# A change to a kernel

A Trainium2 kernel in raw Bass. Each change is traced through the code before it is run; then its result is given, and at the end why.

## The inputs

From the reference program:

~~~python
kernel_name = 'mk_recurrent_d2_jaxref_r8_86a2d3'
~~~

The reference program's inputs, by name, type and shape:

~~~text
L0_attn_x: float32 [8, 512, 128]
L0_attn_ln_w: float32 [4, 128]
L0_attn_ln_b: float32 [4, 128]
L0_attn_log_dt: float32 [4, 128]
L0_attn_A_re_log: float32 [4, 128, 32]
L0_attn_A_im: float32 [4, 128, 32]
L0_attn_C_re: float32 [4, 128, 32]
L0_attn_C_im: float32 [4, 128, 32]
L0_attn_D_skip: float32 [4, 128]
L0_attn_W_out: float32 [4, 256, 128]
L0_attn_b_out: float32 [4, 256]
L0_ffn_weight_fp8: float32 [128, 128]
L0_ffn_bias: float32 [128]
L0_ffn_input_scale: float32 [1]
L0_ffn_weight_scale: float32 [1]
L1_attn_time_decay: float32 [128, 1]
L1_attn_time_first: float32 [128, 1]
L1_attn_time_mix: float32 [1, 1, 128]
L1_attn_Wk: float32 [128, 128]
L1_attn_Wv: float32 [128, 128]
L1_attn_Wr: float32 [128, 128]
L1_attn_Wo: float32 [128, 128]
L1_ffn_gate_w: float32 [8, 128]
L1_ffn_shared_gate: float32 [256, 128]
L1_ffn_shared_up: float32 [256, 128]
L1_ffn_shared_down: float32 [128, 256]
L1_ffn_r_gate: float32 [8, 256, 128]
L1_ffn_r_up: float32 [8, 256, 128]
L1_ffn_r_down: float32 [8, 128, 256]
~~~

## The kernel

This version passes the check below. Parts that the changes do not touch are left out, as marked.

~~~python
from contextlib import ExitStack
import numpy as np
import concourse.bass as bass
from concourse import mybir
P = 128
ARENA = 30656
B, T, H = 8, 512, 128
C = T // P
NL, NM = 4, 32
NSMALL, NBIG = 32, 16
NPOW = NSMALL + NBIG
QH = 16
NQ = H // QH
# ... lines 14 to 19 stand in the diff
LN2_HI = 0.693145751953125
LN2_LO = float(np.log(2) - 0.693145751953125)
# ... lines 22 to 25 left out
AX = mybir.AxisListType.X
F32, BF16, I32, U32 = mybir.dt.float32, mybir.dt.bfloat16, mybir.dt.int32, mybir.dt.uint32
def ds(i, n=1):
    return bass.ds(i, n)
def build(nc, d):
    with ExitStack() as ctx:
        def sb(name, shape, dt=F32):
            return ctx.enter_context(nc.sbuf_tensor(name, shape, dt))
        def pb(name, shape):
            return ctx.enter_context(nc.psum_tensor(name, shape, F32))
        def sem(name):
            return ctx.enter_context(nc.semaphore(name))
        const = sb("const", [P, CW])
        ident = sb("ident", [P, P])
        spectra = sb("spectra", [P, NL, C, NK, H])
# ... lines 41 to 51 left out
        routed = sb("routed", [P, E * (2 * F + 2 * H)])
# ... lines 53 to 59 left out
        strict = const[:, 12 * P + T:12 * P + T + P]
        class Carve:
            def __init__(self, at):
                self.at = at
            def __call__(self, *shape):
                n = int(np.prod(shape))
                v = arena[:, self.at:self.at + n]
                self.at += n
                assert self.at <= ARENA
                if len(shape) == 1:
                    return v
                names = [chr(97 + i) for i in range(len(shape))]
                return v.rearrange(f"p ({' '.join(names)}) -> p {' '.join(names)}",
                                   **dict(zip(names, shape)))
        cut = Carve(0)
# ... lines 75 to 87 left out
        iota = cut(NPOW)
# ... lines 89 to 100 left out
        cut = Carve(0)
# ... lines 102 to 117 left out
        idle = sb("idle", [P, 4])
        assert cut.at <= kgen_end
        tmps, at = [None], 0
        for dist in range(1, C):
            n = (C - dist) * H
            tmps.append(tmp[:, at:at + NK * n].rearrange("p (k n) -> p k n", k=NK))
# ... lines 124 to 142 stand in the diff
        ek = cut(T)
        kv = cut(T)
# ... lines 145 to 150 left out
        tr = cut(T)
        tg = cut(T)
# ... lines 153 to 193 stand in the diff
        wts_in = sem("wts_in")
        x_in_s = sem("x_in_s")
        exps_ready = sem("exps_ready")
        iota_ready = sem("iota_ready")
# ... lines 198 to 235 left out
        glu_tanh = sem("glu_tanh")
# ... lines 237 to 243 stand in the diff
        small_w = sem("small_w")
# ... lines 245 to 249 left out
        xT_ready = sem("xT_ready")
        xm_step = sem("xm_step")
        kvr_psum = sem("kvr_psum")
        kmin_ready = sem("kmin_ready")
# ... lines 254 to 260 stand in the diff
        gu_psum = sem("gu_psum")
# ... lines 262 to 268 left out
        down_psum = sem("down_psum")
# ... lines 270 to 281 stand in the diff
        sil_ready = sem("sil_ready")
        hr_ready = sem("hr_ready")
        hr_turned = sem("hr_turned")
# ... lines 285 to 298 stand in the diff
            u = q % 2
            eng.wait_ge(v_ready, 2 * (q + 1))
            if q >= 2:
                eng.wait_ge(taps_psum, q - 1)
            for l in range(NL):
                rows = slice(NM * l, NM * (l + 1))
                if e is nc.scalar:
                    e.copy(vbd[rows, u, :, l, :], v[rows, u, :, :]).then_inc(done, 1)
# ... lines 307 to 312 left out
        def run_steps(eng, step, rstd0=None):
# ... lines 314 to 326 left out
        def run_batches(eng, batch):
            batch(0, 0)
            batch(1, 1)
            with eng.Fori(1, B // 2 - 1) as i:
                for u in range(2):
                    batch(2 * i + u, u)
            batch(B - 2, 0)
            batch(B - 1, 1)
# ... lines 335 to 347 stand in the diff
            return not isinstance(n, int) or n >= v
        @block.sync
        def _(sp):
            sp.dma_start(raw[:, 1:5, :], d["modes"]).then_inc(modes_in, 16)
            for l in range(NL):
                sp.dma_start(raw[NM * l:NM * (l + 1), 0, :],
                             d["log_dt"][l:l + 1, :].partition_broadcast(NM)).then_inc(modes_in, 16)
            sp.dma_start(const[:, :], d["const"]).then_inc(const_in, 16)
            sp.dma_start(ident[:, :], d["ident"]).then_inc(const_in, 16)
            sp.dma_start(ln_w_rows[:, :, :], d["ln_w"].partition_broadcast(P)).then_inc(rows_in, 16)
            sp.dma_start(d_row, d["d_skip"]).then_inc(rows_in, 16)
            sp.dma_start(cols[:, :], d["cols"]).then_inc(rows_in, 16)
            sp.dma_start(x_in, d["x"]).then_inc(x_in_s, 16)
            sp.dma_start(w_glu[:, :, :], d["w_glu"]).then_inc(wts_in, 16)
            sp.dma_start(biases_raw, d["biases"].partition_broadcast(3)).then_inc(wts_in, 16)
            sp.dma_start(w8[:, :], d["w8"]).then_inc(wts_in, 16)
            sp.dma_start(w_attn[:, :, :], d["w_attn"]).then_inc(wts_in, 16)
            sp.dma_start(w_gate[:, :], d["w_gate"]).then_inc(wts_in, 16)
            sp.dma_start(w_sgu[:, :, :], d["w_sgu"]).then_inc(wts_in, 16)
# ... lines 367 to 387 stand in the diff
            sp.wait_ge(out_s, 16 * B)
        @block.gpsimd
        def _(pool):
            pool.iota(iota[:, 0:NSMALL], pattern=[[1, NSMALL]], base=0, channel_multiplier=0,
# ... lines 392 to 410 stand in the diff
                for j, (lo, n) in enumerate(((0, NSMALL), (NSMALL, NBIG))):
                    pool.tensor_tensor(decay[:, cs, lo:lo + n],
                                       small[:, 1 + j, cs].unsqueeze(2).broadcast_to([P, H // 2, n]),
                                       iota[:, lo:lo + n].unsqueeze(1).broadcast_to([P, H // 2, n]),
# ... lines 415 to 470 left out
            def step(k, first, last):
                if not last:
                    rstd(lstats, lrstd, k + 2, k_par(k))
                if not first:
                    n = k - 2
                    pool.wait_ge(glu_ready, n + 1)
                    hb = h[:, ds(n % B), :, :].squeeze(1) if not isinstance(n, int) else h[:, n % B, :, :]
                    pool.tensor_tensor(hb, hb, prod[:, k_par(k), :, :], ALU.add).then_inc(h_ready, 1)
                if last and k < NL * B:
                    first_residual(k - (NL * B - 2))
                if last and 0 <= k - (NL * B - 1) < 2:
                    rstd(nstats, nrstd, k - (NL * B - 1), (k - (NL * B - 1)) % 2)
            run_steps(pool, step, rstd0=lambda n: rstd(lstats, lrstd, n, n % 2))
            def scaled(n, u):
                pool.wait_ge(mx_tanh, n + 1)
                pool.tensor_tensor(sc[:, u, 1, :], sc[:, u, 0, :], pconst[:, 5, :], ALU.mult).then_inc(sc_ready, 1)
# ... lines 487 to 495 stand in the diff
                    rstd(nstats, nrstd, n + 2, u)
                if follows(n, 1):
# ... lines 498 to 522 stand in the diff
            act.activation(dcol[:, 0:1], cols[:, 5:6], ACT.Exp).then_inc(dcols, 1)
            act.activation(dcol[:, 2:3], cols[:, 6:7], ACT.Exp).then_inc(dcols, 1)
            act.wait_ge(dcols, 1)
            act.activation(dcol[:, 1:2], dcol[:, 0:1], ACT.Exp, scale=-1.0).then_inc(dcols, 1)
            act.wait_ge(decay_ready, 1)
            act.activation(small[:, 9, :], small[:, 3, :], ACT.Sin, scale=TWO_PI).then_inc(small_sin, 1)
            act.activation(small[:, 10, :], small[:, 3, :], ACT.Sin, scale=TWO_PI / 2).then_inc(small_sin, 1)
# ... lines 530 to 599 left out
            def step(k, first, last):
                u = k_par(k)
                if not last or k + 1 < NL * B:
                    make_zn(k + 1, 1 - u)
                if not (isinstance(k, int) and (k < 1 or k > NL * B)):
                    n = k - 1
                    act.wait_ge(y_psum, n + 1)
                    if not (isinstance(n, int) and n < 2):
                        act.wait_ge(glu_psum, n - 1)
                    act.activation(y[:, 1 - u, :], ybank[1 - u][:, :], ACT.Gelu_apprx_tanh).then_inc(y_ready, 1)
                if not first:
                    n = k - 2
                    act.wait_ge(glu_psum, n + 1)
                    if not (isinstance(n, int) and n < 2):
                        act.wait_ge(glu_ready, n - 1)
                    act.activation(th[:, u, :, :],
                                   glbank[:, :, :].rearrange("p a (c o) -> p (a c) o", c=2)[:, :, H:2 * H],
                                   ACT.Tanh, scale=0.5).then_inc(glu_tanh, 1)
            run_steps(act, step)
# ... lines 619 to 632 stand in the diff
                    .then_inc(fo_ready, 1)
                act.wait_ge(attn_psum, n + 1)
                nc.scalar.copy(sa[:, ds(n), :, :].squeeze(1), ybank[1][:, :].rearrange("p (c h) -> p c h", c=C))\
# ... lines 636 to 641 left out
            def second(n, u):
# ... lines 643 to 649 left out
                def gate_tanh(f):
# ... lines 651 to 653 left out
                    act.activation(tg, glbank[:, 0, :], ACT.Tanh, scale=0.5).then_inc(tg_ready, 1)
# ... lines 655 to 659 left out
                if follows(n, 2):
                    norm1(n + 2, u)
                gate_tanh(1)
                if follows(n, 2):
# ... lines 664 to 690 stand in the diff
            for q in range(NQ):
                u = q % 2
                bank = (zbank if u == 0 else glbank)[0:NSMALL, 0:2, :]\
# ... lines 694 to 699 left out
                for c in range(QH):
                    pe.matmul(bank[:, c, :], pow_re[:, u, c, 0:NSMALL], vbd_re[:, u, c, :, :],
                              start=True, stop=False)
                    mm = pe.matmul(bank[:, c, :], pow_im[:, u, c, 0:NSMALL], vbd_im[:, u, c, :, :],
# ... lines 704 to 745 left out
            def step(k, first, last):
# ... lines 747 to 754 left out
                if not (isinstance(k, int) and (k < 1 or k > NL * B)):
# ... lines 756 to 762 left out
                    for c in range(C):
                        for m in range(NK):
                            mm = pe.matmul(ybank[1 - u][:, c * P:(c + 1) * P], acc[:, 1 - u, m, c * H:(c + 1) * H],
                                           inv[:, m, :], start=False, stop=(c == C - 1 and m == NK - 1))
                    mm.then_inc(y_psum, 1)
                if not first:
# ... lines 769 to 776 left out
                    for a in range(2):
                        pe.matmul(glbank[:, a, :], ones3[:, :], bg, start=True, stop=False)
                        for c in range(2):
                            mm = pe.matmul(glbank[:, a, c * 2 * H:(c + 1) * 2 * H],
                                           y[:, u, (2 * a + c) * P:(2 * a + c + 1) * P], wg,
                                           start=False, stop=(c == 1))
                    mm.then_inc(glu_psum, 1)
            run_steps(pe, step)
# ... lines 785 to 791 stand in the diff
            def logits(n, u):
                pe.wait_ge(xT_ready, n + 1)
                for c in range(C):
                    mm = pe.matmul(ybank[0][:, c * E:(c + 1) * E], xT[:, u, c * P:(c + 1) * P], w_gate[:, :],
                                   start=True, stop=True)
                mm.then_inc(logit_psum, 1)
            def kvr(n):
# ... lines 799 to 802 left out
                for m in range(3):
                    mm = pe.matmul(zbank[:, m, :], w_attn[:, m, :], xm, start=True, stop=True)
                mm.then_inc(kvr_psum, 1)
            def outputs(n, u):
# ... lines 807 to 809 left out
                for c in range(C):
                    for f in range(2):
                        mm = pe.matmul(xbank[:, c * H:(c + 1) * H], hs[:, u, f, c * P:(c + 1) * P], w_sd[:, f, :],
                                       start=(f == 0), stop=(f == 1))
                mm.then_inc(down_psum, 1)
                pe.wait_ge(rw_ready, n + 1)
                if at_least(n, 1):
                    pe.wait_ge(sa_ready, n)
                for c in range(C):
# ... lines 819 to 828 stand in the diff
                    if f or at_least(n, 1):
                        pe.wait_ge(ffn_step, 2 * (2 * n + f))
                    for m in range(2):
                        mm = pe.matmul(glbank[:, m, :], w_sgu[:, m, f * P:(f + 1) * P], xT[:, u, :],
                                       start=True, stop=True)
                    mm.then_inc(gu_psum, 1)
                gate_up(0)
                if follows(n, 1):
# ... lines 837 to 842 stand in the diff
                if follows(n, 2):
# ... lines 844 to 893 stand in the diff
            links = [0]
            def link(ins):
                links[0] += 1
                ins.then_inc(dve_chain, 1)
                dve.wait_ge(dve_chain, links[0])
            def tt(o, a, b, op):
                link(dve.tensor_tensor(o, a, b, op))
            def ts(o, a, s1, s2, op0, op1=None):
                link(dve.tensor_scalar(o, a, s1, s2, op0) if op1 is None
                     else dve.tensor_scalar(o, a, s1, s2, op0, op1))
            def stt(o, a, s, b, op0, op1):
                link(dve.scalar_tensor_tensor(out=o, in0=a, scalar=s, in1=b, op0=op0, op1=op1))
# ... lines 906 to 1124 left out
            link(dve.memset(s_num[:, 0:1], 0.0))
            link(dve.memset(s_den[:, 0:1], 0.0))
            def mix(n, u):
                dve.wait_ge(xT_ready, n + 1)
                dve.tensor_scalar(xm, xT[:, u, :], cols[:, 4:5], None, ALU.mult).then_inc(xm_step, 1)
# ... lines 1130 to 1171 stand in the diff
                dve.scalar_tensor_tensor(out=den, in0=ek, scalar=dcol[:, 2:3], in1=s_den[:, 0:T], op0=ALU.mult,
                                         op1=ALU.add).then_inc(wkv_step, 1)
                dve.wait_ge(wkv_step, w + 3)
                dve.scalar_tensor_tensor(out=num, in0=kv, scalar=dcol[:, 2:3], in1=s_num[:, 0:T], op0=ALU.mult,
# ... lines 1176 to 1257 stand in the diff
def constants():
# ... lines 1259 to 1315 left out
~~~

## The check

Each version is built for the chip and then run in the instruction-level simulator with its race detector on. The run must end, and the outputs must be finite and agree with the reference within bounds. A version can fail by a data race, a semaphore race, a deadlock, NaN or inf, wrong values, a read of memory that it has not written, or a refusal by the build. The simulator fills memory that was never written with NaN and refuses most reads of bytes that still belong to an earlier tile.

## Change 1, to the kernel above

~~~diff
--- before.py
+++ after.py
@@ -14,6 +14,8 @@
 NK = 3
 E, F = 8, 256
 NT = 40
+REGION = B * T + P
+XROW = H + 1
 FMAX8 = 448.0
 EPS = 1e-5
 TWO_PI = 6.283185
@@ -124,19 +126,16 @@
             at += NK * n
         stats = sb("stats", [P, 2, C, 6])
         rs = sb("rs", [P, 2, 8, C])
-        pconst = sb("pconst", [P, 6, C])
+        pconst = sb("pconst", [P, 7, C])
         x1 = x_again
         sa = g0
         fo = h
-        xs = spectra[:, :, :, :, :].rearrange("p a b c d -> p (a b c d)")[:, 0:B * T]\
-            .rearrange("p (b c h) -> p b c h", b=B, c=C)
-        l8_flat = spectra[:, :, :, :, :].rearrange("p a b c d -> p (a b c d)")[:, B * T:B * T + B * C * E]
-        l8 = l8_flat.rearrange("p (b c e) -> p b c e", b=B, c=C)
         cut = Carve(q8_at)
         sg = cut(T)
         xn1 = cut(2, C, H)
         xT = cut(2, T)
         xm = cut(T)
+        xs = cut(2, C, XROW)
         moe_at = cut.at
         cut = Carve(3 * B * T)
         kmin = cut(T)
@@ -153,41 +152,49 @@
         sl = cut(T)
         hs = cut(2, 2, T)
         assert cut.at <= q8_at
-        rt = Carve(3 * B * T)(6, B * C * E)
+        tile_tmp = Carve(3 * B * T)(2, NT, E)
         cut = Carve(moe_at)
         sil = cut(2, F)
         h_r = cut(2, F)
         xt_r = cut(2, P)
         hT_r = cut(2, 2 * P)
-        xtok = cut(2, P)
-        ytok = cut(2, P)
-        cut3 = Carve(3 * B * T)
-        gat = cut3(2, C, H)
-        tot = cut3(2, C, H)
-        oh16 = sb("oh16", [P, B * C * E], BF16)
+        xtok = cut(4, XROW)
+        ytok = cut(4, P)
+        gat = Carve(3 * B * T)(B, C, H)
+        assert 4 * B * T <= moe_at
+        lt = sb("lt", [P, C, E])
+        pick = sb("pick", [P, C, E])
+        oh16 = sb("oh16", [P, C * E], BF16)
+        cum16 = sb("cum16", [P, E], BF16)
+        count = sb("count", [P, E])
+        place = sb("place", [P, C, E])
+        region = sb("region", [P, E])
+        id_f = sb("id_f", [P, B * C])
+        ids = sb("ids", [P, 8], U32)
+        blank = sb("blank", [P, XROW])
         strict16 = sb("strict16", [P, P], BF16)
         ones16 = sb("ones16", [P, P], BF16)
         etab = sb("etab", [P, 6, E])
-        mx = sb("mx", [P, B, C])
-        emin = sb("emin", [P, B * C])
+        mx = sb("mx", [P, 2, C])
+        emin = sb("emin", [P, C])
         sc = sb("sc", [P, 2, 2, C])
-        slot_f = sb("slot_f", [P, B * C])
-        slot = sb("slot", [P, B * C], U32)
-        tile_f = rt[:, 5, :].rearrange("p (t e) -> p t e", e=E)
+        slot_f = sb("slot_f", [P, C])
+        slot = sb("slot", [P, 2, C], U32)
         tile_n = sb("tile_n", [P, NT])
+        tile_s = sb("tile_s", [P, NT])
         tile_e = sb("tile_e", [P, NT], I32)
+        tile_row = sb("tile_row", [P, NT], I32)
+        blank_row = sb("blank_row", [P, E], I32)
         iota_e = sb("iota_e", [P, E])
         iota_t = sb("iota_t", [P, NT])
         ones_e = sb("ones_e", [P, E])
-        run_mask = sb("run_mask", [P, E, B * C])
-        zero_tile = sb("zero_tile", [P, H])
         dcol = sb("dcol", [P, 4])
         zbank = pb("zbank", [P, NK, T])
         glbank = pb("glbank", [P, 2, T])
         ybank = [pb("ybank0", [P, T]), pb("ybank1", [P, T])]
         xbank = pb("xbank", [P, T])
-        x_sorted = nc.dram_tensor("x_sorted", [NT * P, H], F32).ap()
-        y_sorted = nc.dram_tensor("y_sorted", [NT * P, H], F32).ap()
+        x_sorted = nc.dram_tensor("x_sorted", [E * REGION + P, XROW], F32).ap()
+        y_routed = nc.dram_tensor("y_routed", [B * T + P, H], F32).ap()
         modes_in = sem("modes_in")
         const_in = sem("const_in")
         rows_in = sem("rows_in")
@@ -237,7 +244,7 @@
         glu_ready = sem("glu_ready")
         h_ready = sem("h_ready")
         zero_ready = sem("zero_ready")
-        zeros_out = sem("zeros_out")
+        blanks_out = sem("blanks_out")
         routed_in = sem("routed_in")
         x_again_in = sem("x_again_in")
         out_s = sem("out_s")
@@ -254,7 +261,7 @@
         ek_ready = sem("ek_ready")
         tr_ready = sem("tr_ready")
         logit_psum = sem("logit_psum")
-        logit_step = sem("logit_step")
+        place_step = sem("place_step")
         mx_tanh = sem("mx_tanh")
         sc_ready = sem("sc_ready")
         xs_ready = sem("xs_ready")
@@ -270,12 +277,13 @@
         fo_ready = sem("fo_ready")
         w_half = sem("w_half")
         route_step = sem("route_step")
-        oh_ready = sem("oh_ready")
+        masks_ready = sem("masks_ready")
         rank_psum = sem("rank_psum")
-        slot_ready = sem("slot_ready")
+        tables_ready = sem("tables_ready")
         pool_consts = sem("pool_consts")
-        scattered = sem("scattered")
-        tiles_in = [sem(f"tiles_in_{u}") for u in range(2)]
+        scattered = [sem(f"scattered_{u}") for u in range(2)]
+        tiles_in = [sem(f"tiles_in_{u}") for u in range(4)]
+        ids_ready = sem("ids_ready")
         tile_turned = sem("tile_turned")
         tile_copied = sem("tile_copied")
         gur_psum = sem("gur_psum")
@@ -285,14 +293,15 @@
         hT_ready = sem("hT_ready")
         y_r_psum = sem("y_r_psum")
         ytok_ready = sem("ytok_ready")
-        stored = [sem(f"stored_{u}") for u in range(2)]
-        gathered = [sem(f"gathered_{u}") for u in range(2)]
+        stored = [sem(f"stored_{u}") for u in range(4)]
+        routed_back = [sem(f"routed_back_{b}") for b in range(B)]
         tot_ready = sem("tot_ready")
         tot_silu = sem("tot_silu")
         final_step = sem("final_step")
         dcols = sem("dcols")
         RSTD = 11
         WKV = 7
+        PLACE = 12
         CONV = 7
         block = ctx.enter_context(nc.Block())
         def vbd_copies(eng, e, q, v, vbd, done):
@@ -335,13 +344,15 @@
         def follows(n, ahead):
             return not isinstance(n, int) or n + ahead < B
         def run_tiles(eng, step):
-            for k in range(6):
-                step(k, k % 2)
-            with eng.Fori(3, NT // 2) as i:
-                for u in range(2):
-                    step(2 * i + u, u)
+            def at(k, u, rounds):
+                step(k, u, lambda back: rounds * 2 + (u - back) // 4)
+            for k in range(8):
+                at(k, k, 0)
+            with eng.Fori(1, NT // 8) as i:
+                for u in range(8):
+                    at(8 * i + u, u, i)
             for k in range(NT, NT + 4):
-                step(k, k % 2)
+                at(k, k - NT, NT // 8)
         def live(k, back):
             return not isinstance(k, int) or 0 <= k - back < NT
         def at_least(n, v):
@@ -367,21 +378,30 @@
             sp.dma_start(w_sd[:, :, :], d["w_sd"]).then_inc(wts_in, 16)
             sp.wait_ge(kgen_idle, 1)
             sp.dma_start(x_again, d["x"]).then_inc(x_again_in, 16)
-            sp.wait_ge(pool_consts, 6)
-            sp.dma_start(x_sorted.rearrange("(t p) h -> p t h", p=P),
-                         zero_tile[:, :].unsqueeze(1).broadcast_to([P, NT, H])).then_inc(zeros_out, 16)
+            sp.wait_ge(pool_consts, 7)
+            sp.dma_start(x_sorted[E * REGION:, :], blank[:, :]).then_inc(blanks_out, 16)
             sp.wait_ge(g0_ready, B)
             sp.dma_start(routed[:, :], d["w_routed"]).then_inc(routed_in, 16)
-            sp.wait_ge(scattered, 16 * B * C)
-            def load(i, u, past):
-                if past:
-                    sp.wait_ge(tile_turned, i - 1)
-                sp.dma_start(xtok[:, u, :], x_sorted[ds(i * P, P), :]).then_inc(tiles_in[u], 16)
+            sp.wait_ge(tables_ready, 3)
+            for e in range(E):
+                row = sp.value_load(blank_row[0:1, e:e + 1], min_val=0, max_val=E * REGION - P)
+                sp.dma_start(x_sorted[ds(row, P), :], blank[:, :]).then_inc(blanks_out, 16)
+            sp.wait_ge(blanks_out, 16 * (E + 1))
             for u in range(2):
-                load(u, u, False)
-            with sp.Fori(1, NT // 2) as i:
-                for u in range(2):
-                    load(2 * i + u, u, True)
+                sp.wait_ge(scattered[u], 16 * C * B // 2)
+            def load(k, u, quarter):
+                if live(k, 0):
+                    row = sp.value_load(tile_row[0:1, ds(k)], min_val=0, max_val=E * REGION)
+                    if at_least(k, 4):
+                        sp.wait_ge(tile_turned, k - 3)
+                        sp.wait_ge(ids_ready, k - 3)
+                    sp.dma_start(xtok[:, u % 4, :], x_sorted[ds(row, P), :]).then_inc(tiles_in[u % 4], 16)
+            run_tiles(sp, load)
+            for u in range(4):
+                sp.wait_ge(stored[u], 16 * NT // 4)
+            for b in range(B):
+                sp.dma_start(gat[:, b, :, :], y_routed[b * T:(b + 1) * T, :].rearrange("(c p) h -> p c h", p=P))\
+                    .then_inc(routed_back[b], 16)
             for b in range(B):
                 sp.wait_ge(final_step, 3 * (b + 1))
                 sp.dma_start(d["out"][:, b, :, :], x1[:, b, :, :]).then_inc(out_s, 16)
@@ -392,19 +412,23 @@
                       allow_small_or_imprecise_dtypes=True).then_inc(iota_ready, 1)
             pool.iota(iota[:, NSMALL:NPOW], pattern=[[1, NBIG]], base=0, channel_multiplier=0,
                       allow_small_or_imprecise_dtypes=True).then_inc(iota_ready, 1)
-            for m, value in enumerate((-0.5, H / 4, H * EPS, H ** 0.5, -0.5 * H ** 0.5, 0.5)):
+            for m, value in enumerate((-0.5, H / 4, H * EPS, H ** 0.5, -0.5 * H ** 0.5, 0.5, 1.0)):
                 pool.memset(pconst[:, m, :], value).then_inc(iota_ready, 1)
             pool.memset(vbd_re, 0.0).then_inc(iota_ready, 1)
-            pool.memset(zero_tile[:, :], 0.0).then_inc(pool_consts, 1)
+            pool.memset(blank[:, 0:H], 0.0).then_inc(pool_consts, 1)
+            pool.iota(blank[:, H:XROW], pattern=[[1, 1]], base=B * T, channel_multiplier=1,
+                      allow_small_or_imprecise_dtypes=True).then_inc(pool_consts, 1)
+            pool.iota(id_f[:, :], pattern=[[P, B * C]], base=0, channel_multiplier=1,
+                      allow_small_or_imprecise_dtypes=True).then_inc(pool_consts, 1)
+            pool.iota(region[:, :], pattern=[[REGION, E]], base=0, channel_multiplier=0,
+                      allow_small_or_imprecise_dtypes=True).then_inc(pool_consts, 1)
             pool.iota(iota_e[:, :], pattern=[[1, E]], base=0, channel_multiplier=0,
                       allow_small_or_imprecise_dtypes=True).then_inc(pool_consts, 1)
             pool.iota(iota_t[:, :], pattern=[[1, NT]], base=0, channel_multiplier=0,
                       allow_small_or_imprecise_dtypes=True).then_inc(pool_consts, 1)
             pool.memset(ones_e[:, :], 1.0).then_inc(pool_consts, 1)
-            pool.memset(run_mask[:, :, 1:], 1.0).then_inc(pool_consts, 1)
-            pool.memset(run_mask[:, :, 0:1], 0.0).then_inc(pool_consts, 1)
             pool.memset(ones3[:, :], 1.0).then_inc(iota_ready, 1)
-            pool.wait_ge(iota_ready, 10)
+            pool.wait_ge(iota_ready, 11)
             pool.wait_ge(decay_ready, 1)
             for half in range(2):
                 cs = slice(half * H // 2, (half + 1) * H // 2)
@@ -487,9 +511,20 @@
                 pool.wait_ge(sc_ready, 2 * n + 1)
                 pool.tensor_tensor(sc[:, u, 1, :], sc[:, u, 1, :], pconst[:, 5, :], ALU.add).then_inc(sc_ready, 1)
                 pool.wait_ge(sc_ready, 2 * n + 2)
-                pool.tensor_tensor(xs[:, ds(n), :, :].squeeze(1), xn1[:, u, :, :],
+                if at_least(n, 2):
+                    pool.wait_ge(scattered[u], 16 * C * (n // 2))
+                    pool.wait_ge(xs_ready, 2 * (n - 1))
+                pool.tensor_tensor(xs[:, u, :, 0:H], xn1[:, u, :, :],
                                    sc[:, u, 1, :].unsqueeze(2).broadcast_to([P, C, H]), ALU.mult).then_inc(xs_ready, 1)
+                pool.tensor_tensor(xs[:, u, :, H], id_f[:, ds(n * C, C)], pconst[:, 6, :], ALU.mult).then_inc(xs_ready, 1)
+            def scatter(n, u):
+                pool.wait_ge(place_step, PLACE * (n + 1))
+                pool.wait_ge(xs_ready, 2 * (n + 1))
+                for c in range(C):
+                    pool.indirect_dma_start(x_sorted, bass.IndirectOffsetOnAxis(ap=slot[:, u, c:c + 1], axis=0),
+                                            xs[:, u, c, :], None).then_inc(scattered[u], 16)
             scaled(0, 0)
+            scatter(0, 0)
             def second(n, u):
                 if follows(n, 2):
                     first_residual(n + 2)
@@ -498,25 +533,15 @@
                     scaled(n + 1, 1 - u)
                 pool.wait_ge(wkv_step, WKV * (n + 1))
                 pool.tensor_tensor(ratio, num, den, ALU.mult).then_inc(ratio_ready, 1)
-            run_batches(pool, second)
-            pool.wait_ge(slot_ready, 1)
-            pool.wait_ge(xs_ready, B)
-            pool.wait_ge(zeros_out, 16)
-            for b in range(B):
-                for c in range(C):
-                    j = b * C + c
-                    pool.indirect_dma_start(x_sorted, bass.IndirectOffsetOnAxis(ap=slot[:, j:j + 1], axis=0),
-                                            xs[:, b, c, :], None).then_inc(scattered, 16)
-            for u in range(2):
-                pool.wait_ge(stored[u], 16 * NT // 2)
-            for b in range(B):
-                if b >= 2:
-                    pool.wait_ge(tot_ready, b - 1)
-                for c in range(C):
-                    j = b * C + c
-                    pool.indirect_dma_start(gat[:, b % 2, c, :], None, y_sorted,
-                                            bass.IndirectOffsetOnAxis(ap=slot[:, j:j + 1], axis=0))\
-                        .then_inc(gathered[b % 2], 16)
+                if follows(n, 1):
+                    scatter(n + 1, 1 - u)
+            for n in range(B):
+                second(n, n % 2)
+            for n in range(NT):
+                pool.wait_ge(ytok_ready, n + 1)
+                pool.wait_ge(ids_ready, n + 1)
+                pool.indirect_dma_start(y_routed, bass.IndirectOffsetOnAxis(ap=ids[:, n % 8:n % 8 + 1], axis=0),
+                                        ytok[:, n % 4, :], None).then_inc(stored[n % 4], 16)
         @block.scalar
         def _(act):
             act.wait_ge(rows_in, 48)
@@ -619,14 +644,14 @@
             def norm1(n, u):
                 act.wait_ge(nrstd, RSTD * (n + 1))
                 if at_least(n, 2):
-                    act.wait_ge(xs_ready, n - 1)
+                    act.wait_ge(xs_ready, 2 * (n - 1))
                 normalize(xn1[:, u, :, :], x1[:, ds(n), :, :].squeeze(1), u, (xn1_ready, xn1_ready))
             def take_turned(n, u):
                 act.wait_ge(xn1_turned, n + 1)
                 nc.scalar.copy(xT[:, u, :], ybank[0][:, :]).then_inc(xT_ready, 1)
             def best_tanh(n, u):
-                act.wait_ge(logit_step, 2 * (n + 1))
-                act.activation(sc[:, u, 0, :], mx[:, ds(n), :].squeeze(1), ACT.Tanh, scale=0.5).then_inc(mx_tanh, 1)
+                act.wait_ge(place_step, PLACE * n + 2)
+                act.activation(sc[:, u, 0, :], mx[:, u, :], ACT.Tanh, scale=0.5).then_inc(mx_tanh, 1)
             def take_outputs(n):
                 act.wait_ge(down_psum, n + 1)
                 nc.scalar.copy(fo[:, ds(n), :, :].squeeze(1), xbank[:, :].rearrange("p (c h) -> p c h", c=C))\
@@ -664,27 +689,23 @@
                     take_turned(n + 2, u)
             run_batches(act, second)
             take_outputs(B - 1)
-            def step(k, u):
+            def step(k, u, quarter):
                 if live(k, 1):
                     n = k - 1
                     act.wait_ge(gur_psum, n + 1)
                     if at_least(n, 2):
                         act.wait_ge(hr_ready, n - 1)
-                    act.activation(sil[:, 1 - u, :], glbank[:, 1 - u, 0:F], ACT.Silu).then_inc(sil_ready, 1)
-                if live(k, 3):
-                    n = k - 3
-                    act.wait_ge(y_r_psum, n + 1)
-                    if at_least(n, 2):
-                        act.wait_ge(stored[1 - u], 16 * (n // 2))
-                    nc.scalar.copy(ytok[:, 1 - u, :], (xbank[:, 0:P] if u else zbank[:, 2, 0:P])).then_inc(ytok_ready, 1)
+                    act.activation(sil[:, (u - 1) % 2, :], glbank[:, (u - 1) % 2, 0:F], ACT.Silu).then_inc(sil_ready, 1)
                 if live(k, 4):
                     n = k - 4
-                    act.wait_ge(ytok_ready, n + 1)
-                    act.dma_start(y_sorted[ds(n * P, P), :], ytok[:, u, :]).then_inc(stored[u], 16)
+                    act.wait_ge(y_r_psum, n + 1)
+                    if at_least(n, 4):
+                        act.wait_ge(stored[u % 4], 16 * quarter(4))
+                    nc.scalar.copy(ytok[:, u % 4, :], (xbank[:, 0:P] if u % 2 else zbank[:, 2, 0:P])).then_inc(ytok_ready, 1)
             run_tiles(act, step)
             for b in range(B):
                 act.wait_ge(tot_ready, b + 1)
-                act.activation(tot[:, b % 2, :, :], tot[:, b % 2, :, :], ACT.Silu).then_inc(tot_silu, 1)
+                act.activation(gat[:, b, :, :], gat[:, b, :, :], ACT.Silu).then_inc(tot_silu, 1)
         @block.tensor
         def _(pe):
             pe.wait_ge(const_in, 32)
@@ -785,7 +806,7 @@
             def turn(n, u):
                 pe.wait_ge(xn1_ready, C * (n + 1))
                 if at_least(n, 1):
-                    pe.wait_ge(logit_step, 2 * n - 1)
+                    pe.wait_ge(place_step, PLACE * n - 4)
                 for c in range(C):
                     mm = pe.transpose(ybank[0][:, c * P:(c + 1) * P], xn1[:, u, c, :], ident[:, :])
                 mm.then_inc(xn1_turned, 1)
@@ -819,10 +840,20 @@
                     mm = pe.matmul(ybank[1][:, c * H:(c + 1) * H], rw[:, u, c * P:(c + 1) * P], w_attn[:, 3, :],
                                    start=True, stop=True)
                 mm.then_inc(attn_psum, 1)
+            def ranks(n):
+                pe.wait_ge(place_step, PLACE * n + 6)
+                rank = ybank[0][:, C * E:2 * C * E]
+                pe.matmul(rank, strict16[:, :], oh16[:, :], start=True, stop=False)
+                for c in range(1, C):
+                    pe.matmul(rank[:, c * E:], ones16[:, :], oh16[:, 0:(C - c) * E], start=False, stop=False)
+                pe.matmul(rank, ones16[:, :], cum16[:, :].unsqueeze(1).broadcast_to([P, C, E]),
+                          start=False, stop=True).then_inc(rank_psum, 1)
             turn(0, 0)
             pe.wait_ge(w_half, 2)
             logits(0, 0)
             kvr(0)
+            pe.wait_ge(masks_ready, 3)
+            ranks(0)
             turn(1, 1)
             def second(n, u):
                 def gate_up(f):
@@ -837,6 +868,8 @@
                     logits(n + 1, 1 - u)
                 if at_least(n, 1):
                     outputs(n - 1, 1 - u)
+                if follows(n, 1):
+                    ranks(n + 1)
                 gate_up(1)
                 if follows(n, 1):
                     kvr(n + 1)
@@ -844,50 +877,47 @@
                     turn(n + 2, u)
             run_batches(pe, second)
             outputs(B - 1, 1)
-            pe.wait_ge(oh_ready, 3)
-            pe.wait_ge(xT_ready, B)
-            pe.matmul(ybank[0][:, 0:B * C * E], strict16[:, :], oh16[:, :], start=True, stop=True)
-            pe.matmul(ybank[0][:, B * C * E:2 * B * C * E], ones16[:, :], oh16[:, :],
-                      start=True, stop=True).then_inc(rank_psum, 1)
-            pe.wait_ge(slot_ready, 2)
+            pe.wait_ge(place_step, PLACE * B)
+            pe.matmul(ybank[0][:, 0:E], ones16[:, :], cum16[:, :], start=True, stop=True).then_inc(rank_psum, 1)
+            pe.wait_ge(tables_ready, 3)
             pe.wait_ge(routed_in, 16)
             pe.wait_ge(fo_ready, B)
             pe.wait_ge(sa_ready, B)
-            def step(k, u):
+            def step(k, u, quarter):
                 def expert(n):
                     return pe.value_load(tile_e[0:1, ds(n)], min_val=0, max_val=E - 1)
                 e_up = expert(k - 1) if live(k, 1) else None
-                e_down = expert(k - 3) if live(k, 3) else None
+                e_down = expert(k - 4) if live(k, 4) else None
                 if live(k, 0):
-                    pe.wait_ge(tiles_in[u], 16 * (k // 2 + 1))
+                    pe.wait_ge(tiles_in[u % 4], 16 * (quarter(0) + 1))
                     if at_least(k, 2):
                         pe.wait_ge(tile_copied, k - 1)
-                    pe.transpose(zbank[:, u, 0:P], xtok[:, u, :], ident[:, :]).then_inc(tile_turned, 1)
-                if live(k, 1):
-                    n, e = k - 1, e_up
-                    pe.wait_ge(tile_copied, n + 1)
+                    pe.transpose(zbank[:, u % 2, 0:P], xtok[:, u % 4, 0:H], ident[:, :]).then_inc(tile_turned, 1)
+                if live(k, 4):
+                    n, e = k - 4, e_down
+                    pe.wait_ge(hT_ready, n + 1)
                     if at_least(n, 2):
-                        pe.wait_ge(hr_ready, n - 1)
-                    pe.matmul(glbank[:, 1 - u, :], xt_r[:, 1 - u, :], routed[:, ds(e * (2 * F), 2 * F)],
-                              start=True, stop=True).then_inc(gur_psum, 1)
-                if live(k, 2):
-                    n = k - 2
+                        pe.wait_ge(ytok_ready, n - 1)
+                    out = xbank[:, 0:P] if u % 2 else zbank[:, 2, 0:P]
+                    for f in range(2):
+                        mm = pe.matmul(out, hT_r[:, u % 2, f * P:(f + 1) * P],
+                                       routed[:, ds(e * (2 * H) + E * 2 * F + f * H, H)], start=(f == 0), stop=(f == 1))
+                    mm.then_inc(y_r_psum, 1)
+                if live(k, 3):
+                    n, v = k - 3, (u - 3) % 2
                     pe.wait_ge(hr_ready, n + 1)
                     if at_least(n, 2):
                         pe.wait_ge(hT_ready, n - 1)
                     for f in range(2):
-                        mm = pe.transpose(ybank[u][:, f * P:(f + 1) * P], h_r[:, u, f * P:(f + 1) * P], ident[:, :])
+                        mm = pe.transpose(ybank[v][:, f * P:(f + 1) * P], h_r[:, v, f * P:(f + 1) * P], ident[:, :])
                     mm.then_inc(hr_turned, 1)
-                if live(k, 3):
-                    n, e = k - 3, e_down
-                    pe.wait_ge(hT_ready, n + 1)
+                if live(k, 1):
+                    n, v, e = k - 1, (u - 1) % 2, e_up
+                    pe.wait_ge(tile_copied, n + 1)
                     if at_least(n, 2):
-                        pe.wait_ge(ytok_ready, n - 1)
-                    out = xbank[:, 0:P] if u else zbank[:, 2, 0:P]
-                    for f in range(2):
-                        mm = pe.matmul(out, hT_r[:, 1 - u, f * P:(f + 1) * P],
-                                       routed[:, ds(e * (2 * H) + E * 2 * F + f * H, H)], start=(f == 0), stop=(f == 1))
-                    mm.then_inc(y_r_psum, 1)
+                        pe.wait_ge(hr_ready, n - 1)
+                    pe.matmul(glbank[:, v, :], xt_r[:, v, :], routed[:, ds(e * (2 * F), 2 * F)],
+                              start=True, stop=True).then_inc(gur_psum, 1)
             run_tiles(pe, step)
         @block.vector
         def _(dve):
@@ -1130,42 +1160,97 @@
                 dve.wait_ge(xm_step, 2 * n + 1)
                 dve.scalar_tensor_tensor(out=xm[:, 1:T], in0=xT[:, u, 0:T - 1], scalar=dcol[:, 3:4],
                                          in1=xm[:, 1:T], op0=ALU.mult, op1=ALU.add).then_inc(xm_step, 1)
-            def best_logits(n):
+            def place_tokens(n, u):
+                w = PLACE * n
+                cE = [P, C, E]
+                l8 = ybank[0][:, 0:C * E].rearrange("p (c e) -> p c e", c=C)
+                rank = ybank[0][:, C * E:2 * C * E].rearrange("p (c e) -> p c e", c=C)
+                oh = oh16[:, :].rearrange("p (c e) -> p c e", c=C)
                 dve.wait_ge(logit_psum, n + 1)
-                l8n = l8[:, ds(n), :, :].squeeze(1)
-                dve.tensor_copy(l8n, ybank[0][:, 0:C * E].rearrange("p (c e) -> p c e", c=C)).then_inc(logit_step, 1)
-                dve.wait_ge(logit_step, 2 * n + 1)
-                dve.tensor_reduce(mx[:, ds(n), :].squeeze(1), l8n, AX, ALU.max).then_inc(logit_step, 1)
+                dve.tensor_copy(lt[:, :, :], l8).then_inc(place_step, 1)
+                yield
+                dve.wait_ge(place_step, w + 1)
+                dve.tensor_reduce(mx[:, u, :], lt[:, :, :], AX, ALU.max).then_inc(place_step, 1)
+                yield
+                dve.wait_ge(place_step, w + 2)
+                dve.tensor_tensor(pick[:, :, :], lt[:, :, :], mx[:, u, :].unsqueeze(2).broadcast_to(cE),
+                                  ALU.is_ge).then_inc(place_step, 1)
+                yield
+                dve.wait_ge(place_step, w + 3)
+                dve.scalar_tensor_tensor(out=pick[:, :, :], in0=pick[:, :, :], scalar=-float(E),
+                                         in1=iota_e[:, :].unsqueeze(1).broadcast_to(cE),
+                                         op0=ALU.mult, op1=ALU.add).then_inc(place_step, 1)
+                yield
+                dve.wait_ge(place_step, w + 4)
+                dve.tensor_reduce(emin[:, :], pick[:, :, :], AX, ALU.min).then_inc(place_step, 1)
+                yield
+                dve.wait_ge(place_step, w + 5)
+                dve.tensor_tensor(oh, pick[:, :, :], emin[:, :].unsqueeze(2).broadcast_to(cE),
+                                  ALU.is_equal).then_inc(place_step, 1)
+                yield
+                dve.wait_ge(place_step, w + 6)
+                dve.tensor_reduce(count[:, :], oh.rearrange("p c e -> p e c"), AX, ALU.add).then_inc(place_step, 1)
+                yield
+                dve.wait_ge(rank_psum, n + 1)
+                dve.wait_ge(place_step, w + 7)
+                dve.tensor_tensor(place[:, :, :], rank, region[:, :].unsqueeze(1).broadcast_to(cE),
+                                  ALU.add).then_inc(place_step, 1)
+                yield
+                dve.tensor_tensor(cum16[:, :], cum16[:, :], count[:, :], ALU.add).then_inc(place_step, 1)
+                yield
+                dve.wait_ge(place_step, w + 8)
+                dve.tensor_tensor(place[:, :, :], place[:, :, :], oh, ALU.mult).then_inc(place_step, 1)
+                yield
+                dve.wait_ge(place_step, w + 10)
+                dve.tensor_reduce(slot_f[:, :], place[:, :, :], AX, ALU.add).then_inc(place_step, 1)
+                yield
+                dve.wait_ge(place_step, w + 11)
+                if at_least(n, 2):
+                    dve.wait_ge(scattered[u], 16 * C * (n // 2))
+                dve.tensor_copy(slot[:, u, :], slot_f[:, :]).then_inc(place_step, 1)
+                yield
+            dve.memset(cum16[:, :], 0.0).then_inc(masks_ready, 1)
+            dve.tensor_copy(strict16[:, :], strict).then_inc(masks_ready, 1)
+            dve.memset(ones16[:, :], 1.0).then_inc(masks_ready, 1)
+            dve.wait_ge(pool_consts, 7)
             mix(0, 0)
-            best_logits(0)
+            dve.wait_ge(masks_ready, 3)
+            for _ in place_tokens(0, 0):
+                pass
             def second(n, u):
+                routing = place_tokens(n + 1, 1 - u) if follows(n, 1) else iter(())
                 dve.wait_ge(kvr_psum, n + 1)
                 if at_least(n, 1):
                     dve.wait_ge(ek_ready, n)
                 dve.tensor_scalar(kmin, zbank[:, 0, :], 60.0, None, ALU.min).then_inc(kmin_ready, 1)
                 if follows(n, 1):
                     mix(n + 1, 1 - u)
+                next(routing, None)
                 if follows(n, 2):
                     dve.wait_ge(x1_step, 2 * (n + 3))
                     norm_stats(x1[:, ds(n + 2), :, :].squeeze(1), u, nstats)
-                if follows(n, 1):
-                    best_logits(n + 1)
+                next(routing, None)
                 w = WKV * n
                 if at_least(n, 1):
                     dve.wait_ge(wkv_step, w)
                 dve.wait_ge(ek_ready, n + 1)
                 dve.tensor_tensor(kv, ek, zbank[:, 1, :], ALU.mult).then_inc(wkv_step, 1)
+                next(routing, None)
                 step_decay = dcol[:, 1:2].broadcast_to([P, T])
                 dve.tensor_tensor_scan(s_den[:, 1:T + 1], step_decay, ek, 0.0, ALU.mult, ALU.add).then_inc(wkv_step, 1)
+                next(routing, None)
                 dve.wait_ge(wkv_step, w + 1)
                 dve.tensor_tensor_scan(s_num[:, 1:T + 1], step_decay, kv, 0.0, ALU.mult, ALU.add).then_inc(wkv_step, 1)
+                next(routing, None)
                 def shared(f):
                     dve.wait_ge(tg_ready, 2 * n + f + 1)
                     dve.scalar_tensor_tensor(out=sl, in0=tg, scalar=1.0, in1=glbank[:, 0, :], op0=ALU.add,
                                              op1=ALU.mult).then_inc(ffn_step, 1)
+                    next(routing, None)
                     dve.wait_ge(ffn_step, 2 * (2 * n + f) + 1)
                     dve.tensor_tensor(hs[:, u, f, :], sl, glbank[:, 1, :], ALU.mult).then_inc(ffn_step, 1)
                 shared(0)
+                next(routing, None)
                 if at_least(n, 1):
                     dve.wait_ge(ratio_ready, n)
                 dve.wait_ge(wkv_step, w + 2)
@@ -1176,82 +1261,68 @@
                                          op1=ALU.add).then_inc(wkv_step, 1)
                 dve.wait_ge(wkv_step, w + 4)
                 dve.tensor_scalar(den, den, 1e-9, None, ALU.add).then_inc(wkv_step, 1)
+                next(routing, None)
+                next(routing, None)
                 dve.wait_ge(wkv_step, w + 6)
                 dve.reciprocal(den, den).then_inc(wkv_step, 1)
+                next(routing, None)
                 shared(1)
+                for _ in routing:
+                    pass
                 dve.wait_ge(ratio_ready, n + 1)
                 dve.wait_ge(tr_ready, n + 1)
                 dve.scalar_tensor_tensor(out=rw[:, u, :], in0=tr, scalar=1.0, in1=ratio, op0=ALU.add,
                                          op1=ALU.mult).then_inc(rw_ready, 1)
             run_batches(dve, second)
-            NJ = B * C
-            def je(x):
-                return x.rearrange("p (j e) -> p j e", e=E)
-            def ej(x):
-                return x.rearrange("p (e j) -> p e j", e=E)
-            l8j = je(l8_flat)
-            mxj = mx[:, :, :].rearrange("p b c -> p (b c)").unsqueeze(2).broadcast_to([P, NJ, E])
-            dve.wait_ge(logit_step, 2 * B)
-            dve.wait_ge(pool_consts, 6)
-            tt(je(rt[:, 0, :]), l8j, mxj, ALU.is_ge)
-            stt(je(rt[:, 1, :]), je(rt[:, 0, :]), -float(E), iota_e[:, :].unsqueeze(1).broadcast_to([P, NJ, E]),
-                ALU.mult, ALU.add)
-            link(dve.tensor_reduce(emin[:, :], je(rt[:, 1, :]), AX, ALU.min))
-            oh = rt[:, 0, :]
-            tt(je(oh), je(rt[:, 1, :]), emin[:, :].unsqueeze(2).broadcast_to([P, NJ, E]), ALU.is_equal)
-            dve.tensor_copy(oh16[:, :], oh).then_inc(oh_ready, 1)
-            dve.tensor_copy(strict16[:, :], strict).then_inc(oh_ready, 1)
-            dve.memset(ones16[:, :], 1.0).then_inc(oh_ready, 1)
-            dve.wait_ge(rank_psum, 1)
-            total, until = rt[:, 1, :], rt[:, 2, :]
-            link(dve.tensor_copy(ej(total), je(ybank[0][:, NJ * E:2 * NJ * E]).rearrange("p j e -> p e j")))
-            link(dve.tensor_tensor_scan(until, run_mask[:, :, :].rearrange("p e j -> p (e j)"), total, 0.0,
-                                        ALU.mult, ALU.add))
-            tiles, ends, start = etab[:, 0, :], etab[:, 1, :], etab[:, 2, :]
-            ts(tiles, ej(until)[:, :, NJ - 1], 1.0 / P, 127.0 / P - 0.498, ALU.mult, ALU.add)
+            tiles, ends, start, blank_f, total = [etab[:, i, :] for i in range(5)]
+            dve.wait_ge(rank_psum, B + 1)
+            link(dve.tensor_copy(total, ybank[0][:, 0:E]))
+            tt(blank_f, total, region[:, :], ALU.add)
+            dve.tensor_copy(blank_row[:, :], blank_f).then_inc(tables_ready, 1)
+            ts(tiles, total, 1.0 / P, 127.0 / P - 0.498, ALU.mult, ALU.add)
             ts(tiles, tiles, ROUND, -ROUND, ALU.add, ALU.add)
             link(dve.tensor_tensor_scan(ends, ones_e[:, :], tiles, 0.0, ALU.mult, ALU.add))
-            tt(start, ends, tiles, ALU.subtract)
-            ts(start, start, float(P), None, ALU.mult)
-            before = rt[:, 3, :]
-            tt(before, until, total, ALU.subtract)
-            tt(ej(before), ej(before), start.unsqueeze(2).broadcast_to([P, E, NJ]), ALU.add)
-            tt(je(total), ej(before).rearrange("p e j -> p j e"), je(ybank[0][:, 0:NJ * E]), ALU.add)
-            tt(je(total), je(total), je(oh), ALU.mult)
-            link(dve.tensor_reduce(slot_f[:, :], je(total), AX, ALU.add))
-            dve.tensor_copy(slot[:, :], slot_f[:, :]).then_inc(slot_ready, 1)
-            for lo, hi in ((0, NT // 2), (NT // 2, NT)):
-                tf = tile_f[:, 0:hi - lo, :]
-                tt(tf, iota_t[:, lo:hi].unsqueeze(2).broadcast_to([P, hi - lo, E]),
-                   ends.unsqueeze(1).broadcast_to([P, hi - lo, E]), ALU.is_ge)
-                link(dve.tensor_reduce(tile_n[:, lo:hi], tf, AX, ALU.add))
+            past, their = tile_tmp[:, 0, :, :], tile_tmp[:, 1, :, :]
+            tE = [P, NT, E]
+            tt(past, iota_t[:, :].unsqueeze(2).broadcast_to(tE), ends.unsqueeze(1).broadcast_to(tE), ALU.is_ge)
+            link(dve.tensor_reduce(tile_n[:, :], past, AX, ALU.add))
+            tt(their, past, tiles.unsqueeze(1).broadcast_to(tE), ALU.mult)
+            link(dve.tensor_reduce(tile_s[:, :], their, AX, ALU.add))
+            tt(tile_s[:, :], iota_t[:, :], tile_s[:, :], ALU.subtract)
+            ts(tile_s[:, :], tile_s[:, :], float(P), None, ALU.mult)
+            stt(tile_s[:, :], tile_n[:, :], float(REGION), tile_s[:, :], ALU.mult, ALU.add)
+            ts(tile_s[:, :], tile_s[:, :], float(E * REGION), None, ALU.min)
+            dve.tensor_copy(tile_row[:, :], tile_s[:, :]).then_inc(tables_ready, 1)
             ts(tile_n[:, :], tile_n[:, :], float(E - 1), None, ALU.min)
-            dve.tensor_copy(tile_e[:, :], tile_n[:, :]).then_inc(slot_ready, 1)
-            def step(k, u):
+            dve.tensor_copy(tile_e[:, :], tile_n[:, :]).then_inc(tables_ready, 1)
+            def step(k, u, quarter):
                 if live(k, 0):
                     dve.wait_ge(tile_turned, k + 1)
                     if at_least(k, 2):
                         dve.wait_ge(gur_psum, k - 1)
-                    dve.tensor_copy(xt_r[:, u, :], zbank[:, u, 0:P]).then_inc(tile_copied, 1)
+                    dve.tensor_copy(xt_r[:, u % 2, :], zbank[:, u % 2, 0:P]).then_inc(tile_copied, 1)
+                    if at_least(k, 8):
+                        dve.wait_ge(stored[u % 4], 16 * quarter(4))
+                    dve.tensor_copy(ids[:, u:u + 1], xtok[:, u % 4, H:XROW]).then_inc(ids_ready, 1)
+                if live(k, 3):
+                    n, v = k - 3, (u - 3) % 2
+                    dve.wait_ge(hr_turned, n + 1)
+                    if at_least(n, 2):
+                        dve.wait_ge(y_r_psum, n - 1)
+                    dve.tensor_copy(hT_r[:, v, :], ybank[v][:, 0:2 * P]).then_inc(hT_ready, 1)
                 if live(k, 1):
-                    n = k - 1
+                    n, v = k - 1, (u - 1) % 2
                     dve.wait_ge(sil_ready, n + 1)
                     if at_least(n, 2):
                         dve.wait_ge(hr_turned, n - 1)
-                    dve.tensor_tensor(h_r[:, 1 - u, :], sil[:, 1 - u, :], glbank[:, 1 - u, F:2 * F],
+                    dve.tensor_tensor(h_r[:, v, :], sil[:, v, :], glbank[:, v, F:2 * F],
                                       ALU.mult).then_inc(hr_ready, 1)
-                if live(k, 2):
-                    n = k - 2
-                    dve.wait_ge(hr_turned, n + 1)
-                    if at_least(n, 2):
-                        dve.wait_ge(y_r_psum, n - 1)
-                    dve.tensor_copy(hT_r[:, u, :], ybank[u][:, 0:2 * P]).then_inc(hT_ready, 1)
             run_tiles(dve, step)
             for b in range(B):
-                dve.wait_ge(gathered[b % 2], 16 * C * (b // 2 + 1))
-                dve.tensor_tensor(tot[:, b % 2, :, :], gat[:, b % 2, :, :], fo[:, b, :, :], ALU.add).then_inc(tot_ready, 1)
+                dve.wait_ge(routed_back[b], 16)
+                t = gat[:, b, :, :]
+                dve.tensor_tensor(t, t, fo[:, b, :, :], ALU.add).then_inc(tot_ready, 1)
                 dve.wait_ge(tot_silu, b + 1)
-                t = tot[:, b % 2, :, :]
                 dve.tensor_tensor(t, t, sa[:, b, :, :], ALU.mult).then_inc(final_step, 1)
                 dve.wait_ge(final_step, 3 * b + 1)
                 dve.tensor_tensor(x1[:, b, :, :], x1[:, b, :, :], t, ALU.add).then_inc(final_step, 2)
~~~

### Trace

1. The diff, in order.
- Constants: REGION = 4096+128 = 4224, XROW = 129; `pconst` grows to 7 rows.
- `xs` moves from `spectra` into the arena with 2 slots. `rt` becomes `tile_tmp`. `xtok` and `ytok` get 4 slots, `gat` becomes (B, C, H) and `tot` goes.
- New small tiles. `x_sorted` gets 33920 rows of 129; `y_routed` gets 4224 rows of 128.
- Semaphores: `place_step`, `masks_ready`, `tables_ready`, `scattered[2]`, `tiles_in[4]`, `stored[4]`, `ids_ready`, `routed_back[8]`.
- `run_tiles` unrolls by 8 and passes `quarter`.
- SP: blank rows, register-addressed loads, return loads.
- Pool: constants, per-batch scatter, output scatter by `ids`.
- ACT: waits rescaled, copy moved to stage 4.
- PE: `ranks` in `ybank[0]` and reordered expert stages.
- DVE: `place_tokens` generator, tables, `ids` copy.

2. `iota_ready` is 2 iotas + 7 memsets + `vbd_re` + `ones3` = 11, matching Pool's wait. `pool_consts` is blank memset, blank iota, `id_f`, `region`, `iota_e`, `iota_t`, `ones_e` = 7, matching SP and DVE. Any other wait on `iota_ready` is in omitted lines.

3. Arena. From q8_at: sg 512, xn1 1024, xT 1024, xm 512, xs 1032. From `moe_at`: 512+512+256+512+516+512 = 2820 words. q8_at is not printed, so the sum cannot be formed; `Carve` asserts the bound. The separate tiles shrink, since `run_mask` (1024 B) and `zero_tile` (512 B) leave and `oh16` falls from 512 to 64 B.

4. Who last used the bytes of the new `xs`? Pool writes it after `mx_tanh`, which follows `logits(0)` and DVE's `lt` copy. PE and DVE are in their queues past `run_steps` by then. `tile_tmp` (12288 to 12928) overlays kmin and ek, whose readers finished before DVE's tables. `gat` (12288 to 16384) is loaded only after all four `stored` waits, and those follow the whole expert pipeline. Closed.

5. `place_step` counts in order: lt 1, mx 2, pick 3 and 4, emin 5, oh 6, count 7, place 8, cum 9, product 10, slot_f 11, slot 12. PLACE = 12. The product waits w+8, slot_f waits w+10 and slot waits w+11; each covers its input. `ranks(n)` waits 12n+6, hence cum16 of batch n-1 and oh of batch n. The cum16 update follows the wait `rank_psum, n + 1`, so PE has finished reading.

6. Does DVE overwrite `mx[:, u, :]` before ACT reads batch n-2? Batch n's write needs `logit_psum`, then xT(n), then xn1(n). `norm1(n)` waits `xs_ready, 2 * (n - 1)`, which requires sc of n-2 and so `mx_tanh`. Closed.

7. `ranks` numerics. `start=True` covers columns 32 to 63 and clears bits across the bank, but logits in 0 to 31 are complete and their data stays. The c=1..3 products accumulate on set bits, giving chunk c' the counts of oh[c'-c]; cum16 adds earlier batches. cum16 per partition is at most 32, exact in bf16. `turn(n)` waits 12n-4 = 12(n-1)+8, past the `rank` read, so PE does not hit DVE in this bank.

8. Deadlock in `second(n)`? PE does gate_up(0), logits(n+1), outputs(n-1), ranks(n+1), gate_up(1), kvr, turn(n+2). DVE's seventh `next` issues count; the eighth waits `rank_psum, n + 2`. By then oh is out (sixth, inside shared(0)) and shared(0) needs only gate_up(0). gate_up(1) needs shared(0). Slot waits for scatter(n-1), issued by Pool in second(n-2). Pool's ratio precedes scatter(n+1), and wkv 7 precedes DVE's final drain. No cycle.

9. Reuse of `slot[:, u, :]` and `xs`: for n=2 the wait is 16*4*1 = 64, all four scatters of batch 0; for n=7, 192, batches 1, 3, 5. Batch n cannot increment before `place_step` 12(n+1), so no increment of a later batch can fill a wait. SP's final wait is 256 per parity.

10. Tables. A region takes at most 4096 tokens plus 128 blanks. Largest `blank_row` is 7*4224+4096 = 33664 = E*REGION-P. A spare tile clamps to 33792, and 33792+128 = 33920 is the row count. A last tile ends at most at count+127, inside the blank block. Tile counts: total 0 rounds .494 to 0, 1 rounds .502 to 1, 128 rounds 1.494 to 1. At most 39 tiles carry tokens. Every row loaded has been written.

11. Tile loop counts. k=8: `quarter(4)` = 2+(-4)//4 = 1, so `stored[0] >= 16`, tile 0 done; this guards both ytok slot 0 and ids column 0. k=21 (i=2, u=5): `quarter(0)`+1 = 6 for the sixth tile of slot 1, `quarter(4)` = 4 for tile 13. k=43: 9, tile 35. SP's k=4 waits `tile_turned` 1 and `ids_ready` 1, both readers of xtok slot 0. Tile 4's store cannot start before ytok 4, which waits for tile 0's store, so the counts are unambiguous.

12. Tile-stage cycle? PE at k needs tile_copied(k-1) from DVE k-1, hr(k-3) from DVE k-2, hT(k-4) from DVE k-1. DVE at k needs PE k for turned, hr_turned(k-3) and gur(k-1). DVE's store wait concerns tile k-8, copied by ACT at k-4. ytok(k-6) came at ACT k-2. No cycle. PSUM slots alternate between banks, and h_r waits `sil_ready`, so ACT and DVE do not share a glbank bank at once.

13. DRAM order. Pool no longer waits for blanks before scattering, so are blanks and tokens on common rows? Blanks take [total, total+128) of a region or the tail; slots are below total. They are disjoint by value, and loads wait for `blanks_out` 144 and both `scattered`.

14. Do output scatters overlap? Blank rows carry ids 4096+p. Spare tiles, and the last tiles of different experts, all name those rows, and stores 36 and 37 have no wait between them (only slot reuse at distance 4). The Trainium skill's DMA page says one queue does not order two DMAs' writes. Those rows are never read: returns cover rows 0 to 4095, each named once. So no value is harmed. Whether this write-write overlap on one Pool queue is reported depends on the detector, and the skill does not say.

15. Return: id = p + 128*(4n+c), loaded as row b*512 + c*128 + p, into the same p, b, c. `final_step` reaches 3(b+1) as SP expects.

16. Nothing printed gives wrong values, a hang or an unwritten read. The riskiest access is the unordered discard-row scatter of step 14: a possible B, harmless to data because the return loads stop at row B*T. The bulk of the change is closed by the `place_step`, `scattered` and `stored` counts. The forecast is a pass, with the discard rows as the main doubt.

Verdict before the run: it passes the check (chance of passing: 63 in 100).

### Result

The version failed with a data race.

~~~text
RaceCondition: Single-core race (core 0)
WRITE(y_routed) without proper synchronization with prior op WRITE(y_routed) that updates stored_1 to 64, but this WRITE only waited on stored_1 >= 48. Both are SDMA packets (numbered per (queue, engine) ring, over the whole run, in the order their producers registered them): prior is packet #45 on SWDGE queue 0 (qPoolDynamic) engine 6; current is packet #48 on SWDGE queue 0 (qPoolDynamic) engine 0: different SDMA engines of one queue, and nothing but a waited semaphore orders packets across engines. Remedy: wait the earlier DMA's semaphore before issuing the later one, or keep every packet of [cut]
Prior Instruction I-1412 :  PL DMACopy out=[dt.float32@y_routed_set:[[128, 4224], [1, 128]]] in=[dt.float32@arena_set+28300:[[30656, 128], [1, 128]], dt.uint32@ids_set+5:[[8, 128], [1, 1]], R[Pool_last_index_1410]] queue=qPoolDynamic mode=Copy oob_is_err=True cce_op=AluOpType.bypass single_packet=False ant_dge_precooked=False  update:S[stored_1]+=16
Current Instruction I-1427 :  PL DMACopy out=[dt.float32@y_routed_set:[[128, 4224], [1, 128]]] in=[dt.float32@arena_set+28172:[[30656, 128], [1, 128]], dt.uint32@ids_set:[[8, 128], [1, 1]], R[Pool_last_index_1425]] queue=qPoolDynamic mode=Copy oob_is_err=True cce_op=AluOpType.bypass single_packet=False ant_dge_precooked=False  update:S[stored_0]+=16
~~~

## Trying a fix

Step 14 found this. Prior I-1412, `ids` column 5 and `stored_1` to 64, is tile 13's scatter; current I-1427, column 0 and `stored_0`, is tile 16's. Only `stored_1 >= 48`, tile 9, was waited. The remedy is cut; each store needs its predecessor's completion.

~~~diff
--- before.py
+++ after.py
@@ -541,4 +541,6 @@
                 pool.wait_ge(ytok_ready, n + 1)
                 pool.wait_ge(ids_ready, n + 1)
+                if n:
+                    pool.wait_ge(stored[(n - 1) % 4], 16 * ((n - 1) // 4 + 1))
                 pool.indirect_dma_start(y_routed, bass.IndirectOffsetOnAxis(ap=ids[:, n % 8:n % 8 + 1], axis=0),
                                         ytok[:, n % 4, :], None).then_inc(stored[n % 4], 16)
~~~

Before tile 16, Pool now waits `stored[3] >= 64`, tile 15; that store waited for tile 14, which waited for 13. Every pair of scatters is thus ordered. The next increment of the awaited semaphore comes from tile n+3, issued after the wait, so counts stay unambiguous. A store needs no later Pool instruction, so no cycle arises. Memory use is unchanged. The main doubt is a hidden fault in the return loads or final phase. Chance of passing: 86 in 100.

The patched version passed the check.

By the added wait, every scatter into `y_routed` now follows the completion of the one before it. The run confirms that no race is reported and that the doubted return loads and final phase pass the check; nothing was run on a chip. The patch cures the fault but adds more order than needed: full tiles, which share no discard row, also wait, so output scatters no longer overlap. The discard ids, set from `base=B * T`, are another place to mend.

## Why change 1 failed

The deciding rule is on the Trainium skill's DMA page: nothing orders DMAs across the 16 engines, so two scatters that name one row need a wait on the earlier one's completion. Before the change, `y_sorted[ds(n * P, P), :]` gave each tile its own rows.

On a chip only the discard rows would be uncertain: the return loads read rows 0 to 4095. By the code, only the checker objects (chip not run).

The trace in hindsight. Step 14 found the fault and then discounted it: "whether this write-write overlap on one Pool queue is reported depends on the detector". It let "Those rows are never read" settle the verdict. The check as stated fails a version by a data race, without asking whether the bytes are read later. Step 16 forecast a pass on the same ground: "harmless to data" is true of the rows that the return loads read, but it does not excuse the race.

The example of tiles 36 and 37 was sound in kind: any two tiles that hold blanks, fewer than four apart, meet the condition, since each names row 4096. The counts in steps 10 and 11 stand on recount, and the patched version needed none of them changed.

To carry over. When several in-flight DMAs can write the same rows, discard rows included, check that completion waits order every pair that can share a row, or give each DMA its own rows; the fact that nobody reads those rows does not satisfy a race check.
